# A change to a kernel

A Trainium2 kernel in raw Bass. Each change is traced through the code before it is run; then its result is given, and at the end why.

## The inputs

From the reference program:

~~~python
kernel_name = 'mk_flamingo_gated_d1_seqx_r2_c77b94'
~~~

The reference program's inputs, by name, type and shape:

~~~text
x: float32 [2, 2048, 512]
ctx_1024: float32 [2, 77, 512]
g_xattn: float32 [1]
g_ffn: float32 [1]
L0_xattn_Wq: float32 [512, 512]
L0_xattn_Wk: float32 [512, 512]
L0_xattn_Wv: float32 [512, 512]
L0_xattn_Wo: float32 [512, 512]
L0_ffn_w_gate: int32 [1536, 512]
L0_ffn_w_up: int32 [1536, 512]
L0_ffn_w_down: int32 [512, 1536]
~~~

## The kernel

This version passes the check below. Parts that the changes do not touch are left out, as marked.

~~~python
import concourse.bass as bass
from concourse import mybir
from contextlib import ExitStack
def flamingo_gated_block(
    nc: bass.Bass,
    x: bass.AP,
    ctx_t: bass.AP,
    g_xattn: bass.AP,
    g_ffn: bass.AP,
    wq_t: bass.AP,
    wk_t: bass.AP,
    wv_t: bass.AP,
# ... lines 13 to 18 left out
):
# ... lines 20 to 23 left out
    P = 128
    B, SQ, D = x.shape
    SK = ctx_t.shape[1] // B
    HID = w_gate_t.shape[1]
    H, HD = 16, 32
    SCALE = HD ** -0.5
    NEG = -1e9
    EPS = 1e-5
    W_SCALE = 1.0 / 127.0
    KD = D // P
    TT = 4
    TB = TT * P
    NB = B * SQ // TB
    BPB = SQ // TB
    HG = P // HD
    G = H // HG
    GK = HG * SK
    UH = H // 2
# ... lines 42 to 45 left out
    x_f = x.rearrange("b s d -> (b s) d").rearrange("(n t p) d -> n p t d", p=P, t=TT)
    out_f = out.rearrange("b s d -> (b s) d").rearrange("(n t p) d -> n p t d", p=P, t=TT)
    mid_f = x_mid.rearrange("(n t p) d -> n p t d", p=P, t=TT)
    def t_base(n):
        return 4 + 16 * n
    V_AT = 4 + 4
    M_Q1 = V_AT + 6
    def m_base(n):
        return M_Q1 + 4 + 12 * (n - 1) - (4 if isinstance(n, int) and n == NB else 0)
    def h_base(n):
        return 8 + 8 * (n - 1)
    T_P2 = t_base(NB - 1) + 12
    M_LAST = m_base(NB)
    M_P2 = M_LAST + 8
    H_LAST = h_base(NB - 1) + 4
    ctx = ExitStack()
    with ctx:
        def sb(name, shape, dt=f32, where=ctx):
            return where.enter_context(nc.sbuf_tensor(name, shape, dt))
        def sem(name):
            return ctx.enter_context(nc.semaphore(name))
# ... lines 67 to 70 left out
        gate_ffn = sb("gate_ffn", [P, 1])
        bn = sb("bn", [P, TT, 6])
        mv = sb("mv", [P, TT, 2])
        rstd = sb("rstd", [P, TT])
        nmean = sb("nmean", [P, TT])
        half = sb("half", [P, TT])
        mx = sb("mx", [P, 2, H])
        nmx = sb("nmx", [P, 2, UH])
        den = sb("den", [P, 2, H])
        rden = sb("rden", [P, 2, H])
        raw = sb("raw", [P, 3, KD, P * 2], i32)
        with ExitStack() as a1:
            wq = sb("wq", [P, 2, KD, D], f32r, a1)
            xT = sb("xT", [P, 2, KD, TB], f32r, a1)
            x_ln = sb("x_ln", [P, TT, D], f32, a1)
            wv_stage = sb("wv_stage", [P, KD, D], f32, a1)
        w_gu = sb("w_gu", [P, KD, 2 * HID], f32r)
        with ExitStack() as b1:
            qT = sb("qT", [P, 2, G, TB], f32r, b1)
            K = sb("K", [P, 2, B, G, GK], f32r, b1)
            e = sb("e", [P, 2, H, SK], f32, b1)
        with ExitStack() as b2:
            x2 = sb("x2", [P, 2, TT, D], f32, b2)
            xh = sb("xh", [P, TT, D], f32, b2)
            xT2 = sb("xT2", [P, 2, KD, TB], f32r, b2)
# ... lines 96 to 116 left out
        aT = sb("aT", [P, 2, G, TB], f32r)
        wo = sb("wo", [P, 2, KD, D], f32r)
        x_res = sb("x_res", [P, TT, D])
        psum = ctx.enter_context(nc.psum_tensor("psum", [P, 8, 512], f32))
        s_bank = [psum[:, 0:2, :], psum[:, 2:4, :]]
        t_bank = [psum[:, 4, :], psum[:, 5, :]]
        m_bank = [psum[:, 6, :], psum[:, 7, :]]
# ... lines 124 to 130 left out
        ctx_in, rep_in = sem("ctx_in"), sem("rep_in")
        w_hi = sem("w_hi")
# ... lines 133 to 139 stand in the diff
        rstd_ready = sem("rstd_ready")
        x_normed = sem("x_normed")
        dve_passed, pool_passed = sem("dve_passed"), sem("pool_passed")
        t_full, t_hi, t_free = sem("t_full"), sem("t_hi"), sem("t_free")
        m_full, m_hi, m_free = sem("m_full"), sem("m_hi"), sem("m_free")
        s0_full, s1_full = sem("s0_full"), sem("s1_full")
        mx0_done, mx1_done = sem("mx0_done"), sem("mx1_done")
        s0_shifted = sem("s0_shifted")
# ... lines 148 to 155 stand in the diff
        raw_used = sem("raw_used")
        x2_in = [sem(f"x2_in{i}") for i in range(2)]
        bn2_done, stats2_ready = sem("bn2_done"), sem("stats2_ready")
        var2_eps, rstd2_ready = sem("var2_eps"), sem("rstd2_ready")
        x2_normed = sem("x2_normed")
# ... lines 161 to 164 left out
        def raw_parts():
            gate = w_gate_t.rearrange("(k p) h -> p k h", p=P)
            up = w_up_t.rearrange("(k p) h -> p k h", p=P)
            down = w_down_t.rearrange("(k p) d -> p k d", p=P)
            parts = []
            for m in range(MH):
                c = slice(m * P, (m + 1) * P)
                parts.append(([(gate[:, :, c], slice(0, P)), (up[:, :, c], slice(P, 2 * P))],
                              w_gu[:, :, 2 * P * m:2 * P * (m + 1)]))
            for m in range(0, MH, 2):
                parts.append(([(down[:, m:m + 2, :], None)], w_d[:, m:m + 2, :]))
            return parts
        PARTS = raw_parts()
        block = ctx.enter_context(nc.Block())
        @block.sync
# ... lines 180 to 192 stand in the diff
                    sp.wait_ge(m_free, m_base(n) + 5 + t)
# ... lines 194 to 200 stand in the diff
            sp.dma_start(wv_stage[:, :, :], wv_t.rearrange("(k p) n -> p k n", p=P)).then_inc(wv_in, 16)
            ctx_p = ctx_t.rearrange("(k p) (b s) -> p k b s", p=P, b=B)
            for j in range(HG):
                for b in range(B):
                    sp.dma_start(ctx_rep[:, :, b, j * SK:(j + 1) * SK], ctx_p[:, :, b, :]).then_inc(rep_in, 16)
            sp.dma_start(wo_stage[:, :, :], wo_t.rearrange("(k p) n -> p k n", p=P)).then_inc(wo_in, 16)
# ... lines 207 to 216 stand in the diff
                srcs, _ = PARTS[i]
                for src, cols in srcs:
                    if cols is None:
                        dst = raw[:, i % 3].rearrange("p k c -> p (k c)").rearrange("p (m d) -> p m d", d=D)
# ... lines 221 to 239 stand in the diff
                    sp.wait_ge(m_free, M_P2 + 4 * n + t + 1)
                    sp.dma_start(out_f[n, :, t, :], x2[:, slot, t, :]).then_inc(out_done[slot], 16)
            with sp.Fori(0, NB // 2 - 1) as i:
                for s in range(2):
                    store(2 * i + s, s)
                    sp.wait_ge(out_done[s], 64 * i + 64)
                    load_mid(2 * i + s + 2, s)
            for s in range(2):
                store(NB - 2 + s, s)
            for s in range(2):
                sp.wait_ge(out_done[s], 64 * (NB // 2))
        @block.gpsimd
        def _(pool):
            steps = [0]
            def step(ins):
                steps[0] += 1
                ins.then_inc(const_step, 1)
                pool.wait_ge(const_step, steps[0])
            def select(t, pattern, base, channel, fill, op):
                step(nc.gpsimd.affine_select(out=t, in_=t, compare_op=op, fill=fill, base=base,
                                             pattern=pattern, channel_multiplier=channel))
            nc.gpsimd.memset(half[:, :], -0.5).then_inc(half_ready, 1)
            step(nc.gpsimd.memset(ident[:, :], 0.0))
            select(ident[:, :], [[-1, P]], 0, 1, 1.0, ALU.not_equal)
            def normalise(n):
                pool.wait_ge(stats_ready, 4 * n + 4)
                pool.sem_inc(pool_passed, 1)
                nc.gpsimd.tensor_scalar(rstd[:, :], mv[:, :, 1], 1.0, EPS, ALU.mult, ALU.add).then_inc(var_eps, 1)
                nc.gpsimd.tensor_scalar(nmean[:, :], mv[:, :, 0], -1.0, 0.0, ALU.mult, ALU.add).then_inc(var_eps, 1)
                pool.wait_ge(var_eps, 2 * n + 2)
                nc.gpsimd.tensor_tensor(rstd[:, :], rstd[:, :], half[:, :], ALU.pow).then_inc(rstd_ready, 1)
                pool.wait_ge(rstd_ready, n + 1)
                pool.sem_inc(pool_passed, 1)
                for t in range(TT):
# ... lines 274 to 283 stand in the diff
            select(k_mask[:, :, :], [[-HD, HG], [0, SK]], 0, 1, 0.0, ALU.is_ge)
            select(k_mask[:, :, :], [[HD, HG], [0, SK]], HD - 1, -1, 0.0, ALU.is_ge)
            step(nc.gpsimd.memset(v_mask[:, :, :, :], 1.0))
            for c in range(3):
                m = v_mask[:, c]
                select(m, [[-SK, HG], [0, HD]], CS[c], 1, 0.0, ALU.is_ge)
                select(m, [[SK, HG], [0, HD]], SK - 1 - CS[c], -1, 0.0, ALU.is_ge)
            select(v_mask[:, 2], [[0, HG], [0, HD]], -(2 * CH - CS[2]), 1, 0.0, ALU.is_ge)
# ... lines 292 to 306 stand in the diff
                got[i % 3] += 16 * len(srcs)
                pool.wait_ge(raw_in[i % 3], got[i % 3])
# ... lines 309 to 311 left out
                nc.gpsimd.tensor_copy(dst, src).then_inc(raw_used, 1)
            pool.wait_ge(m_full, m_base(NB - 1))
# ... lines 314 to 333 stand in the diff
                if left:
                    convert(left.pop(0))
                if m == 6:
                    rstd2(1)
            with pool.Fori(1, NB - 1) as n:
                for m in range(MH):
                    h_low(n, m)
                    if m == 6:
                        rstd2(n + 1)
            for m in range(MH):
                h_low(NB - 1, m)
        @block.scalar
        def _(act):
# ... lines 347 to 357 left out
            def t_high(i, slot, dst, src_rows=P):
                act.wait_ge(t_full, i + 1)
                src = t_bank[slot % 2][0:src_rows, :].rearrange("p (c n) -> p c n", c=4)
                nc.scalar.activation(dst, src, ACT.Copy).then_inc(t_hi, 1)
            def x_high(i, t, dst=None):
                t_high(i, t, (xT if dst is None else dst)[:, 0, :, t * P:(t + 1) * P])
            def p_high(n, t, r, at):
                t_high(t_base(n) + at, at, pT[0:CH, 0, 4 * r:4 * r + 4, t * P:(t + 1) * P], CH)
            def m_high(i, slot, dst):
                act.wait_ge(m_full, i + 1)
                nc.scalar.activation(dst, m_bank[slot % 2][:, :], ACT.Copy).then_inc(m_hi, 1)
            def exp0(n, t):
# ... lines 370 to 381 stand in the diff
            for m in range(G):
                for b in range(B):
                    i = B * m + b
                    kv_high(i, K[:, 0, b, m, :], k_full[:, i % 2].rearrange("p h k -> p (h k)"))
            for m in range(G):
# ... lines 387 to 440 stand in the diff
                nc.scalar.activation(th[:, m % 2, :], psum[:, 2 * (m % 2), :], ACT.Tanh, scale=0.5 * W_SCALE)\
# ... lines 442 to 445 left out
            def ffn(n, more):
# ... lines 447 to 451 left out
                if more:
                    for t in range(TT):
                        x_high(T_P2 + 4 * n + 4 + t, t, xT2)
            ffn(0, True)
            with act.Fori(1, NB - 1) as n:
                ffn(n, True)
            ffn(NB - 1, False)
# ... lines 459 to 465 stand in the diff
                nc.vector.bn_aggr(mv[:, t, :], bn[:, t, :]).then_inc(stats_ready, 1)
# ... lines 467 to 469 left out
            def t_low(i, slot, dst, hi, rows=P):
                dve.wait_ge(t_hi, i + 1)
                src = t_bank[slot % 2][0:rows, :].rearrange("p (c n) -> p c n", c=4)
                nc.vector.tensor_tensor(dst, src, hi.bitcast(f32), ALU.subtract).then_inc(t_free, 1)
            def x_low(i, t, of=None):
                of = xT if of is None else of
                c = slice(t * P, (t + 1) * P)
                t_low(i, t, of[:, 1, :, c], of[:, 0, :, c])
            def p_low(n, t, r, at):
                c = slice(t * P, (t + 1) * P)
                rr = slice(4 * r, 4 * r + 4)
                t_low(t_base(n) + at, at, pT[0:CH, 1, rr, c], pT[0:CH, 0, rr, c], CH)
            def m_low(hi_count, slot, dst, hi):
                dve.wait_ge(m_hi, hi_count)
                nc.vector.tensor_tensor(dst, m_bank[slot % 2][:, :], hi.bitcast(f32), ALU.subtract)\
                    .then_inc(m_free, 1)
            def v_low(n, m):
                m_low(h_base(n) + m + 1, m, aT[:, 1, m, :], aT[:, 0, m, :])
            def q_low(hi_count, m):
                m_low(hi_count, m, qT[:, 1, m, :], qT[:, 0, m, :])
            def unit(u):
                return s_bank[u][:, :, 0:GK].rearrange("p g (h k) -> p g h k", h=HG)
            def shift(n, t):
                dve.wait_ge(s0_full, 4 * n + t + 1)
                nc.vector.reduce_max(mx[:, t % 2, 0:UH], unit(0), AX.X).then_inc(mx0_done, 1)
                dve.wait_ge(mx0_done, 4 * n + t + 1)
                for g in range(2):
                    last = nc.vector.tensor_tensor(
                        e[:, t % 2, g * HG:(g + 1) * HG, :], unit(0)[:, g],
                        mx[:, t % 2, g * HG:(g + 1) * HG].unsqueeze(2).to_broadcast([P, HG, SK]), ALU.subtract)
                last.then_inc(s0_shifted, 1)
                dve.wait_ge(s1_full, 4 * n + t + 1)
                nc.vector.reduce_max(mx[:, t % 2, UH:H], unit(1), AX.X).then_inc(mx1_done, 1)
                dve.wait_ge(mx1_done, 4 * n + t + 1)
                nc.vector.tensor_scalar(nmx[:, t % 2, :], mx[:, t % 2, UH:H], -SCALE, None, ALU.mult)\
# ... lines 505 to 519 stand in the diff
                nc.vector.scalar_tensor_tensor(x_res[:, t, :], m_bank[t % 2][:, :], gate_t[:, 0:1], x_res[:, t, :],
                                               ALU.mult, ALU.add).then_inc(m_free, 1)
            for t in range(TT):
                stats(0, t)
            split_lo(1, wq[:, 1], wq_stage[:, :, :], wq[:, 0])
            for t in range(TT):
                x_low(t, t)
            dve.wait_ge(const_step, 5)
            for m in range(G):
                dve.wait_ge(m_full, m + 1)
                for b in range(B):
                    i = B * m + b
                    full = k_full[:, i % 2]
                    nc.vector.tensor_tensor(
                        full, m_bank[m % 2][:, b * SK:(b + 1) * SK].unsqueeze(1).to_broadcast([P, HG, SK]),
                        k_mask[:, :, :], ALU.mult).then_inc(kv_full, 1)
# ... lines 536 to 539 left out
                low.then_inc(m_free, 1)
            for m in range(G):
                q_low(m + 1, m)
            split_lo(2, wo[:, 1], wo_stage[:, :, :], wo[:, 0])
# ... lines 544 to 554 stand in the diff
                        i = G * B + c
                        dve.wait_ge(m_full, V_AT + c + 1)
                        nc.vector.tensor_tensor(
                            full, m_bank[c % 2][0:CH, :].rearrange("p (m n) -> p m n", m=G),
                            v_mask[0:CH, c % 3].rearrange("p h d -> p (h d)").unsqueeze(1).to_broadcast([CH, G, P]),
                            ALU.mult).then_inc(kv_full, 1)
                        dve.wait_ge(kv_full, i + 1)
                        dve.wait_ge(kv_hi, i + 1)
# ... lines 563 to 633 stand in the diff
                nc.vector.bn_stats(bn[:, t, :], x2[:, slot, t, :]).then_inc(bn2_done, 1)
                dve.wait_ge(bn2_done, 4 * n + t + 1)
                dve.sem_inc(dve_passed, 1)
                nc.vector.bn_aggr(mv[:, t, :], bn[:, t, :]).then_inc(stats2_ready, 1)
            def normalise2(n, slot):
                dve.wait_ge(rstd2_ready, n + 1)
                for t in range(TT):
                    nc.vector.tensor_scalar(xh[:, t, :], x2[:, slot, t, :], mv[:, t, 0:1], rstd[:, t:t + 1],
                                            ALU.subtract, ALU.mult).then_inc(x2_normed, 1)
            def hidden(n, m):
                dve.wait_ge(tanh_done, MH * n + m + 1)
                nc.vector.scalar_tensor_tensor(th[:, m % 2, :], th[:, m % 2, :], 1.0, psum[:, 2 * (m % 2), :],
                                               ALU.add, ALU.mult).then_inc(silu_done, 1)
# ... lines 647 to 650 left out
                else:
# ... lines 652 to 662 stand in the diff
                    if more and 2 <= m < 2 + TT:
# ... lines 664 to 678 stand in the diff
                ffn(2 * i + 1, 1, 16 * i + 32, True)
                ffn(2 * i + 2, 0, 16 * i + 32, True)
            ffn(NB - 1, 1, 0, False)
        @block.tensor
        def _(pe):
            def product(dst, terms):
                for j, (stat, mov) in enumerate(terms):
# ... lines 686 to 688 left out
            def t_wait(i, always=False):
                if always or not (isinstance(i, int) and i < 2):
                    pe.wait_ge(t_free, i - 1)
            def m_wait(i):
                if not (isinstance(i, int) and i < 2):
                    pe.wait_ge(m_free, i - 1)
            def transpose_x(i, t, normed, ready, src):
                pe.wait_ge(ready, normed)
                t_wait(i)
                for k in range(KD):
                    last = nc.tensor.transpose(t_bank[t % 2][:, k * P:(k + 1) * P], src[:, t, k * P:(k + 1) * P],
# ... lines 700 to 707 stand in the diff
                    g, c = divmod(4 * r + j, 3)
                    last = nc.tensor.transpose(t_bank[at % 2][0:CH, j * P:(j + 1) * P],
                                               rows[:, g * GK + CS[c]:g * GK + CS[c] + CH], ident[:, :])
                last.then_inc(t_full, 1)
            def query(i, m):
                m_wait(i)
# ... lines 714 to 721 stand in the diff
                        m = 2 * u + g
                        terms = [(qT[:, a, m, t * P:(t + 1) * P], K[:, c, b, m, :]) for a, c in CROSS]
                        if masked:
                            terms.append((ident[:, :], causal[:, :, :].rearrange("p h k -> p (h k)")))
                        last = product(s_bank[u][:, g, 0:GK], terms)
                    last.then_inc((s0_full, s1_full)[u], 1)
            def values(i, m, b, split):
                pe.wait_ge(t_free, split)
                m_wait(i)
                product(m_bank[m % 2][:, :],
                        [(V[0:CH, a, b, 3 * m + c, :], pT[0:CH, d, 3 * m + c, :]) for c in range(3) for a, d in CROSS]
                        ).then_inc(m_full, 1)
            def project(i, t):
                m_wait(i)
                product(m_bank[t % 2][:, :],
                        [(aT[:, a, m, t * P:(t + 1) * P], wo[:, c, m, :]) for m in range(G) for a, c in CROSS]
                        ).then_inc(m_full, 1)
            pe.wait_ge(const_step, 2)
            for t in range(TT):
                transpose_x(t, t, t + 1, x_normed, x_ln)
            pe.wait_ge(ctx_in, 16)
            pe.wait_ge(wk_in, 16)
            for m in range(G):
                m_wait(m)
                product(m_bank[m % 2][:, 0:B * SK],
                        [(wk_stage[:, k, m * P:(m + 1) * P], ctx_stage[:, k, :]) for k in range(KD)]
                        ).then_inc(m_full, 1)
            pe.wait_ge(w_split, 1)
            pe.wait_ge(t_free, 4)
            for m in range(G):
                query(4 + m, m)
            pe.wait_ge(consts_ready, 1)
# ... lines 754 to 761 stand in the diff
                    for c in range(3 * B):
                        m_wait(V_AT + c)
                        product(m_bank[c % 2][0:CH, :],
# ... lines 765 to 815 stand in the diff
                    step(b * BPB, b, b - 1, True, False, True)
                with pe.Fori(b * BPB + 1, (b + 1) * BPB - (b == B - 1)) as n:
                    step(n, b, b, False, False, True)
# ... lines 819 to 827 stand in the diff
                        pe.wait_ge(gu_free, MH * n + m - 1)
                else:
                    pe.wait_ge(gu_free, MH * n + m - 1)
                if weights is not None:
                    pe.wait_ge(raw_used, weights)
                for j in range(2):
                    c = (2 * m + j) * P
                    last = product(psum[:, 2 * (m % 2) + j, :],
                                   [(w_gu[:, k, c:c + P], xT2[:, a, k, :]) for k in range(KD) for a in range(2)])
                last.then_inc(gu_full, 1)
            def down(n, t):
                m_wait(M_P2 + 4 * n + t)
                terms = [(hT[:, a, m, t * P:(t + 1) * P], w_d[:, m, :]) for m in range(MH) for a in range(2)]
                for j, (stat, mov) in enumerate(terms):
                    if t == 0 and j % 2 == 0:
                        pe.wait_ge(h_lo, MH * n + j // 2 + 1)
                    last = nc.tensor.matmul(m_bank[t % 2][:, :], stat, mov, start=(j == 0), stop=(j == len(terms) - 1))
                last.then_inc(m_full, 1)
            def ffn(n, more, first=False):
# ... lines 847 to 861 stand in the diff
            ffn(NB - 1, False)
# ... lines 863 to 886 left out
~~~

## The check

Each version is built for the chip and then run in the instruction-level simulator with its race detector on. The run must end, and the outputs must be finite and agree with the reference within bounds. A version can fail by a data race, a semaphore race, a deadlock, NaN or inf, wrong values, a read of memory that it has not written, or a refusal by the build. The simulator fills memory that was never written with NaN and refuses most reads of bytes that still belong to an earlier tile.

## Change 1, to the kernel above

~~~diff
--- before.py
+++ after.py
@@ -133,7 +133,7 @@
         w_split = sem("w_split")
         kv_full = sem("kv_full")
         kv_hi = sem("kv_hi")
-        x_in = sem("x_in")
+        x_in = [sem(f"x_in{t}") for t in range(TT)]
         bn_done = sem("bn_done")
         stats_ready = sem("stats_ready")
         var_eps = sem("var_eps")
@@ -148,8 +148,8 @@
         nmx_ready = sem("nmx_ready")
         exp0_done, exp1_done = sem("exp0_done"), sem("exp1_done")
         sum_done = sem("sum_done")
-        rden_ready = sem("rden_ready")
-        p_ready = sem("p_ready")
+        rden0_ready, rden1_ready = sem("rden0_ready"), sem("rden1_ready")
+        p0_ready, p1_ready = sem("p0_ready"), sem("p1_ready")
         res_in = [sem(f"res_in{t}") for t in range(TT)]
         mid_out = [sem(f"mid_out{t}") for t in range(TT)]
         raw_in = [sem(f"raw_in{i}") for i in range(3)]
@@ -180,13 +180,16 @@
         def _(sp):
             def load_x(n, first=False):
                 if not first:
-                    sp.wait_ge(t_full, t_base(n - 2) + 10)
-                sp.dma_start(x_ln[:, :, :], x_f[n]).then_inc(x_in, 16)
-            def residual(n, first=False, between={}):
+                    sp.wait_ge(t_full, t_base(n - 2) + 4)
+                for t in range(TT):
+                    sp.dma_start(x_ln[:, t, :], x_f[n, :, t, :]).then_inc(x_in[t], 16)
+            def residual(n, first=False, ahead=False, between={}):
                 for t in range(TT):
                     if not first:
                         sp.wait_ge(mid_out[t], 16 * (n - 1))
                     sp.dma_start(x_res[:, t, :], x_f[n - 1, :, t, :]).then_inc(res_in[t], 16)
+                if ahead:
+                    load_x(n + 2)
                 for i in between.get(-1, []):
                     fetch(i)
                 for t in range(TT):
@@ -194,7 +197,7 @@
                     sp.dma_start(mid_f[n - 1, :, t, :], x_res[:, t, :]).then_inc(mid_out[t], 16)
                     for i in between.get(t, []):
                         fetch(i)
-            sp.dma_start(x_ln[:, :, :], x_f[0]).then_inc(x_in, 16)
+            load_x(0, first=True)
             sp.dma_start(wq_stage[:, :, :], wq_t.rearrange("(k p) n -> p k n", p=P)).then_inc(wq_in, 16)
             sp.dma_start(ctx_stage[:, :, :], ctx_t.rearrange("(k p) n -> p k n", p=P)).then_inc(ctx_in, 16)
             sp.dma_start(wk_stage[:, :, :], wk_t.rearrange("(k p) n -> p k n", p=P)).then_inc(wk_in, 16)
@@ -207,10 +210,10 @@
             sp.wait_ge(t_full, 4)
             load_x(1, first=True)
             load_x(2)
-            residual(1, first=True)
-            with sp.Fori(2, NB - 1) as n:
-                load_x(n + 1)
-                residual(n)
+            residual(1, first=True, ahead=True)
+            with sp.Fori(2, NB - 2) as n:
+                residual(n, ahead=True)
+            residual(NB - 2)
             def fetch(i):
                 if i >= 3:
                     sp.wait_ge(raw_used, i - 2)
@@ -221,19 +224,16 @@
                     else:
                         dst = raw[:, i % 3, :, cols]
                     sp.dma_start(dst, src).then_inc(raw_in[i % 3], 16)
+            def load_mid(n, slot):
+                sp.dma_start(x2[:, slot], mid_f[n]).then_inc(x2_in[slot], 16)
             for i in range(3):
                 fetch(i)
             residual(NB - 1, between={1: [3], 3: [4]})
-            residual(NB, between={-1: [5, 6]})
-            def load_mid(n, slot):
-                sp.dma_start(x2[:, slot], mid_f[n]).then_inc(x2_in[slot], 16)
-            for t in range(TT):
-                sp.wait_ge(mid_out[t], 16 * NB)
-            sp.wait_ge(p_ready, 4 * NB)
-            sp.wait_ge(t_full, T_P2)
+            sp.wait_ge(s1_full, 4 * NB)
             load_mid(0, 0)
             load_mid(1, 1)
-            for i in range(7, len(PARTS)):
+            residual(NB, between={-1: [5, 6], 1: [7], 3: [8]})
+            for i in range(9, len(PARTS)):
                 fetch(i)
             def store(n, slot):
                 for t in range(TT):
@@ -274,10 +274,12 @@
                     nc.gpsimd.tensor_scalar(x_ln[:, t, :], x_ln[:, t, :], nmean[:, t:t + 1], rstd[:, t:t + 1],
                                             ALU.add, ALU.mult).then_inc(x_normed, 1)
             def probabilities(n, t):
-                pool.wait_ge(rden_ready, 4 * n + t + 1)
-                nc.gpsimd.tensor_tensor(e[:, t % 2], e[:, t % 2],
-                                        rden[:, t % 2, :].unsqueeze(2).to_broadcast([P, H, SK]),
-                                        ALU.mult).then_inc(p_ready, 1)
+                for u, (rden_ready, p_ready) in enumerate(((rden0_ready, p0_ready), (rden1_ready, p1_ready))):
+                    hs = slice(u * UH, (u + 1) * UH)
+                    pool.wait_ge(rden_ready, 4 * n + t + 1)
+                    nc.gpsimd.tensor_tensor(e[:, t % 2, hs], e[:, t % 2, hs],
+                                            rden[:, t % 2, hs].unsqueeze(2).to_broadcast([P, UH, SK]),
+                                            ALU.mult).then_inc(p_ready, 1)
             pool.wait_ge(half_ready, 1)
             normalise(0)
             step(nc.gpsimd.memset(k_mask[:, :, :], 1.0))
@@ -292,15 +294,22 @@
             step(nc.gpsimd.memset(causal[:, :, :], 0.0))
             nc.gpsimd.affine_select(out=causal[:, :, :], in_=causal[:, :, :], compare_op=ALU.is_ge, fill=NEG, base=0,
                                     pattern=[[0, HG], [-1, SK]], channel_multiplier=1).then_inc(consts_ready, 1)
-            probabilities(0, 0)
             normalise(1)
-            for t in range(1, TT):
+            for t in range(TT):
                 probabilities(0, t)
-            with pool.Fori(1, NB - 1) as n:
-                probabilities(n, 0)
-                normalise(n + 1)
-                for t in range(1, TT):
+            normalise(2)
+            with pool.Fori(1, NB - 2) as n:
+                for t in range(TT):
                     probabilities(n, t)
+                normalise(n + 2)
+            for t in range(TT):
+                probabilities(NB - 2, t)
+            def rstd2(n):
+                pool.wait_ge(stats2_ready, 4 * n + 4)
+                pool.sem_inc(pool_passed, 1)
+                nc.gpsimd.tensor_scalar(rstd[:, :], mv[:, :, 1], 1.0, EPS, ALU.mult, ALU.add).then_inc(var2_eps, 1)
+                pool.wait_ge(var2_eps, n + 1)
+                nc.gpsimd.tensor_tensor(rstd[:, :], rstd[:, :], half[:, :], ALU.pow).then_inc(rstd2_ready, 1)
             got = [0, 0, 0]
             def convert(i):
                 srcs, dst = PARTS[i]
@@ -314,20 +323,14 @@
             for t in range(TT):
                 probabilities(NB - 1, t)
                 convert(t)
+            rstd2(0)
             for i in range(TT, MH):
                 convert(i)
             pool.wait_ge(m_full, M_LAST + 4)
-            def rstd2(n):
-                pool.wait_ge(stats2_ready, 4 * n + 4)
-                pool.sem_inc(pool_passed, 1)
-                nc.gpsimd.tensor_scalar(rstd[:, :], mv[:, :, 1], 1.0, EPS, ALU.mult, ALU.add).then_inc(var2_eps, 1)
-                pool.wait_ge(var2_eps, n + 1)
-                nc.gpsimd.tensor_tensor(rstd[:, :], rstd[:, :], half[:, :], ALU.pow).then_inc(rstd2_ready, 1)
             def h_low(n, m):
                 pool.wait_ge(h_hi, MH * n + m + 1)
                 nc.gpsimd.tensor_tensor(hT[:, 1, m, :], hid[:, m % 2, :], hT[:, 0, m, :].bitcast(f32),
                                         ALU.subtract).then_inc(h_lo, 1)
-            rstd2(0)
             left = list(range(MH, len(PARTS)))
             for m in range(MH):
                 h_low(0, m)
@@ -370,12 +373,14 @@
                 act.wait_ge(s0_shifted, 4 * n + t + 1)
                 nc.scalar.activation(e[:, t % 2, 0:UH, :], e[:, t % 2, 0:UH, :], ACT.Exp, scale=SCALE)\
                     .then_inc(exp0_done, 1)
-            def exp1(n, t):
+            def exp1(n, t, between=None):
                 act.wait_ge(nmx_ready, 4 * n + t + 1)
                 for h in range(UH):
                     last = nc.scalar.activation(
                         e[:, t % 2, UH + h, :], s_bank[1][:, h // HG, (h % HG) * SK:(h % HG + 1) * SK], ACT.Exp,
                         bias=nmx[:, t % 2, h:h + 1], scale=SCALE, accum_out=den[:, t % 2, UH + h:UH + h + 1])
+                    if h == UH // 2 - 1 and between is not None:
+                        between()
                 last.then_inc(exp1_done, 1)
             for t in range(TT):
                 x_high(t, t)
@@ -387,54 +392,56 @@
                 m_high(4 + m, m, qT[:, 0, m, :])
             split_hi(16, wo_in, wo[:, 0], wo_stage[:, :, :])
             def step(n, values, query):
+                pt_at = 4 if query else 0
+                def p(t, r):
+                    p_high(n, t, r, pt_at + 3 * t + r)
                 exp0(n, 0)
                 if values == "first":
                     for c in range(3 * B):
                         kv_high(G * B + c, V[0:CH, 0, c // 3, :, :].rearrange("p (m c) n -> p m c n", c=3)[:, :, c % 3, :],
                                 v_full[0:CH, c % 2])
                     exp1(n, 0)
+                    for t in range(TT):
+                        x_high(t_base(n) + t, t)
                 else:
-                    m_high(m_base(n), 0, aT[:, 0, 0, :])
-                    exp1(n, 0)
-                    for m in range(1, G):
+                    def weighted(m):
                         m_high(m_base(n) + m, m, aT[:, 0, m, :])
+                        if query:
+                            x_high(t_base(n) + m, m)
+                    weighted(0)
+                    exp1(n, 0, lambda: weighted(1))
+                    weighted(2)
+                    weighted(3)
                 for t in (1, 2):
+                    p(t - 1, 0)
                     exp0(n, t)
-                    p_high(n, t - 1, 0, 3 * t - 3)
+                    p(t - 1, 1)
                     exp1(n, t)
-                    p_high(n, t - 1, 1, 3 * t - 2)
-                    p_high(n, t - 1, 2, 3 * t - 1)
-                at = 6
-                if query:
-                    for t in range(3):
-                        x_high(t_base(n) + 6 + t, t)
+                    p(t - 1, 2)
+                q_at = (m_base(n) + 8) if values != "first" else M_Q1
+                def q(m):
+                    if query:
+                        m_high(q_at + m, m, qT[:, 0, m, :])
+                p(2, 0)
                 exp0(n, 3)
-                if query:
-                    x_high(t_base(n) + 9, 3)
-                    at = 10
-                exp1(n, 3)
-                q_at = (m_base(n) + 8) if values != "first" else M_Q1
-                p_high(n, 2, 0, at)
-                if query:
-                    m_high(q_at, 0, qT[:, 0, 0, :])
-                p_high(n, 2, 1, at + 1)
-                if query:
-                    m_high(q_at + 1, 1, qT[:, 0, 1, :])
-                p_high(n, 2, 2, at + 2)
-                if query:
-                    m_high(q_at + 2, 2, qT[:, 0, 2, :])
-                p_high(n, 3, 0, at + 3)
-                p_high(n, 3, 1, at + 4)
-                if query:
-                    m_high(q_at + 3, 3, qT[:, 0, 3, :])
-                p_high(n, 3, 2, at + 5)
+                p(2, 1)
+                exp1(n, 3, lambda: q(0))
+                p(2, 2)
+                q(1)
+                q(2)
+                p(3, 0)
+                q(3)
+                p(3, 1)
+                p(3, 2)
             step(0, "first", True)
             with act.Fori(1, NB - 1) as n:
                 step(n, "loop", True)
             step(NB - 1, "loop", False)
             for m in range(G):
                 m_high(M_LAST + m, m, aT[:, 0, m, :])
-            for t in range(TT):
+                if m >= 2:
+                    x_high(T_P2 + m - 2, m - 2, xT2)
+            for t in (2, 3):
                 x_high(T_P2 + t, t, xT2)
             def tanh_gate(n, m):
                 act.wait_ge(gu_full, MH * n + m + 1)
@@ -459,7 +466,7 @@
         @block.vector
         def _(dve):
             def stats(n, t):
-                dve.wait_ge(x_in, 16 * n + 16) if t == 0 else None
+                dve.wait_ge(x_in[t], 16 * n + 16)
                 nc.vector.bn_stats(bn[:, t, :], x_ln[:, t, :]).then_inc(bn_done, 1)
                 dve.wait_ge(bn_done, 4 * n + t + 1)
                 dve.sem_inc(dve_passed, 1)
@@ -505,15 +512,17 @@
                     .then_inc(nmx_ready, 1)
             def slot_free(n, t, query):
                 if t >= 2:
-                    dve.wait_ge(t_full, t_base(n) + 3 * (t - 1))
+                    dve.wait_ge(t_full, t_base(n) + (4 if query else 0) + 3 * (t - 1))
                 else:
                     dve.wait_ge(t_full, t_base(n) - 3 + 3 * t)
-            def denominators(n, t):
+            def denominator0(n, t):
                 dve.wait_ge(exp0_done, 4 * n + t + 1)
                 nc.vector.reduce_sum(den[:, t % 2, 0:UH], e[:, t % 2, 0:UH, :], AX.X).then_inc(sum_done, 1)
                 dve.wait_ge(sum_done, 4 * n + t + 1)
+                nc.vector.reciprocal(rden[:, t % 2, 0:UH], den[:, t % 2, 0:UH]).then_inc(rden0_ready, 1)
+            def denominator1(n, t):
                 dve.wait_ge(exp1_done, 4 * n + t + 1)
-                nc.vector.reciprocal(rden[:, t % 2, :], den[:, t % 2, :]).then_inc(rden_ready, 1)
+                nc.vector.reciprocal(rden[:, t % 2, UH:H], den[:, t % 2, UH:H]).then_inc(rden1_ready, 1)
             def residual(n, t):
                 dve.wait_ge(m_full, m_base(n) + 5 + t)
                 dve.wait_ge(res_in[t], 16 * n)
@@ -544,11 +553,21 @@
             dve.wait_ge(gates_tanh, 1)
             nc.vector.tensor_scalar(gate_ffn[:, :], gate_t[:, 1:2], 0.5 * W_SCALE ** 3, None, ALU.mult)\
                 .then_inc(gate_ready, 1)
-            def step(n, values, query):
-                slot = (lambda t: None) if values == "first" else (lambda t: slot_free(n, t, query))
-                slot(0)
+            def step(n, values, query, ahead):
+                first = values == "first"
+                pt_at = 4 if query else 0
+                def p(t, r):
+                    p_low(n, t, r, pt_at + 3 * t + r)
+                def res(t):
+                    if not first:
+                        residual(n, t)
+                def st(t):
+                    if ahead:
+                        stats(n + 2, t)
+                if not first:
+                    slot_free(n, 0, query)
                 shift(n, 0)
-                if values == "first":
+                if first:
                     dve.wait_ge(consts_ready, 1)
                     for c in range(3 * B):
                         full = v_full[0:CH, c % 2]
@@ -563,71 +582,66 @@
                         lo, hi = (V[0:CH, q, c // 3].rearrange("p (m c) n -> p m c n", c=3)[:, :, c % 3, :]
                                   for q in (1, 0))
                         nc.vector.tensor_tensor(lo, full, hi.bitcast(f32), ALU.subtract).then_inc(m_free, 1)
+                    denominator0(n, 0)
+                    denominator1(n, 0)
                     for t in range(TT):
-                        stats(n + 1, t)
-                    denominators(n, 0)
+                        x_low(t_base(n) + t, t)
                 else:
                     for m in range(G):
                         v_low(n, m)
                         if query:
-                            stats(n + 1, m)
+                            x_low(t_base(n) + m, m)
+                        if m == 0:
+                            denominator0(n, 0)
                         if m == 1:
-                            denominators(n, 0)
-                slot(1)
+                            denominator1(n, 0)
+                    slot_free(n, 1, query)
                 shift(n, 1)
-                p_low(n, 0, 0, 0)
-                p_low(n, 0, 1, 1)
-                if values != "first":
-                    residual(n, 0)
-                p_low(n, 0, 2, 2)
-                denominators(n, 1)
-                if values != "first":
-                    residual(n, 1)
+                p(0, 0)
+                denominator0(n, 1)
+                p(0, 1)
+                res(0)
+                denominator1(n, 1)
+                p(0, 2)
+                st(0)
+                res(1)
                 slot_free(n, 2, query)
                 shift(n, 2)
-                p_low(n, 1, 0, 3)
-                p_low(n, 1, 1, 4)
-                if values != "first":
-                    residual(n, 2)
-                p_low(n, 1, 2, 5)
-                if query:
-                    x_low(t_base(n) + 6, 0)
-                denominators(n, 2)
-                if values != "first":
-                    residual(n, 3)
-                at = 6
-                if query:
-                    x_low(t_base(n) + 7, 1)
-                    x_low(t_base(n) + 8, 2)
-                    at = 10
+                p(1, 0)
+                denominator0(n, 2)
+                p(1, 1)
+                res(2)
+                denominator1(n, 2)
+                p(1, 2)
+                st(1)
+                res(3)
                 slot_free(n, 3, query)
                 shift(n, 3)
-                if query:
-                    x_low(t_base(n) + 9, 3)
-                q_at = (h_base(n) + 5) if values != "first" else 5
-                p_low(n, 2, 0, at)
-                if query:
-                    q_low(q_at, 0)
-                p_low(n, 2, 1, at + 1)
-                denominators(n, 3)
-                if query:
-                    q_low(q_at + 1, 1)
-                p_low(n, 2, 2, at + 2)
-                if query:
-                    q_low(q_at + 2, 2)
-                p_low(n, 3, 0, at + 3)
-                p_low(n, 3, 1, at + 4)
-                if query:
-                    q_low(q_at + 3, 3)
-                p_low(n, 3, 2, at + 5)
-            step(0, "first", True)
-            with dve.Fori(1, NB - 1) as n:
-                step(n, "loop", True)
-            step(NB - 1, "loop", False)
-            for m in range(G):
-                m_low(H_LAST + m + 1, m, aT[:, 1, m, :], aT[:, 0, m, :])
+                q_at = (h_base(n) + 5) if not first else 5
+                def q(m):
+                    if query:
+                        q_low(q_at + m, m)
+                p(2, 0)
+                denominator0(n, 3)
+                p(2, 1)
+                st(2)
+                q(0)
+                denominator1(n, 3)
+                p(2, 2)
+                st(3)
+                q(1)
+                q(2)
+                p(3, 0)
+                q(3)
+                p(3, 1)
+                p(3, 2)
             for t in range(TT):
-                residual(NB, t)
+                stats(1, t)
+            step(0, "first", True, True)
+            with dve.Fori(1, NB - 2) as n:
+                step(n, "loop", True, True)
+            step(NB - 2, "loop", True, False)
+            step(NB - 1, "loop", False, False)
             def stats2(n, slot, t, arrived):
                 if t == 0:
                     dve.wait_ge(x2_in[slot], arrived)
@@ -652,11 +666,10 @@
                     dve.wait_ge(h_lo, MH * n + m - 1)
                 nc.vector.tensor_tensor(hid[:, m % 2, :], th[:, m % 2, :], psum[:, 2 * (m % 2) + 1, :], ALU.mult)\
                     .then_inc(gu_free, 1)
-            def result(n, slot):
-                for t in range(TT):
-                    dve.wait_ge(m_full, M_P2 + 4 * n + t + 1)
-                    nc.vector.scalar_tensor_tensor(x2[:, slot, t, :], m_bank[t % 2][:, :], gate_ffn[:, 0:1],
-                                                   x2[:, slot, t, :], ALU.mult, ALU.add).then_inc(m_free, 1)
+            def result(n, slot, t):
+                dve.wait_ge(m_full, M_P2 + 4 * n + t + 1)
+                nc.vector.scalar_tensor_tensor(x2[:, slot, t, :], m_bank[t % 2][:, :], gate_ffn[:, 0:1],
+                                               x2[:, slot, t, :], ALU.mult, ALU.add).then_inc(m_free, 1)
             def ffn(n, slot, arrived, more):
                 for m in range(MH):
                     hidden(n, m)
@@ -664,15 +677,29 @@
                         stats2(n + 1, 1 - slot, m - 2, arrived)
                     if more and m == 8:
                         normalise2(n + 1, 1 - slot)
-                if more:
-                    for t in range(TT):
+                for t in (0, 1):
+                    if more:
                         x_low(T_P2 + 4 * n + 4 + t, t, xT2)
-                result(n, slot)
+                result(n, slot, 0)
+                for t in (2, 3):
+                    if more:
+                        x_low(T_P2 + 4 * n + 4 + t, t, xT2)
+                for t in range(1, TT):
+                    result(n, slot, t)
             for t in range(TT):
                 stats2(0, 0, t, 16)
-            normalise2(0, 0)
-            for t in range(TT):
-                x_low(T_P2 + t, t, xT2)
+            for m in range(G):
+                m_low(H_LAST + m + 1, m, aT[:, 1, m, :], aT[:, 0, m, :])
+                if m == 0:
+                    normalise2(0, 0)
+                if m >= 2:
+                    x_low(T_P2 + m - 2, m - 2, xT2)
+            residual(NB, 0)
+            x_low(T_P2 + 2, 2, xT2)
+            residual(NB, 1)
+            x_low(T_P2 + 3, 3, xT2)
+            residual(NB, 2)
+            residual(NB, 3)
             dve.wait_ge(gate_ready, 1)
             ffn(0, 0, 16, True)
             with dve.Fori(0, NB // 2 - 1) as i:
@@ -700,8 +727,8 @@
                                                ident[:, :])
                 last.then_inc(t_full, 1)
             def transpose_p(n, t, r, at):
-                if r == 0:
-                    pe.wait_ge(p_ready, 4 * n + t + 1)
+                if r < 2:
+                    pe.wait_ge((p0_ready, p1_ready)[r], 4 * n + t + 1)
                 t_wait(t_base(n) + at)
                 rows = e[:, t % 2].rearrange("p h k -> p (h k)")
                 for j in range(4):
@@ -714,8 +741,10 @@
                 product(m_bank[m % 2][:, :],
                         [(wq[:, a, k, m * P:(m + 1) * P], xT[:, c, k, :]) for k in range(KD) for a, c in CROSS]
                         ).then_inc(m_full, 1)
-            def scores(n, t, b, masked):
+            def scores(n, t, b, masked, rows=None):
                 for u in range(2):
+                    if rows is not None:
+                        pe.wait_ge(m_free, rows[u])
                     if not (isinstance(n, int) and n == 0 and t == 0):
                         pe.wait_ge((s0_shifted, exp1_done)[u], 4 * n + t)
                     for g in range(2):
@@ -754,8 +783,19 @@
             def step(n, b, b_before, masked, first, more):
                 base = None if first else m_base(n)
                 q_at = M_Q1 if first else base + 8
-                pe.wait_ge(m_free, 8 if first else (m_base(n)))
-                scores(n, 0, b, masked)
+                pt_at = 4 if more else 0
+                def p(t, r):
+                    transpose_p(n, t, r, pt_at + 3 * t + r)
+                def xt(t):
+                    if more:
+                        transpose_x(t_base(n) + t, t, 4 * n + 5 + t, x_normed, x_ln)
+                def o(t):
+                    if not first:
+                        project(base + 4 + t, t)
+                def q(m):
+                    if more:
+                        query(q_at + m, m)
+                scores(n, 0, b, masked, (8, 8) if first else (m_base(n) - 2, m_base(n)))
                 if first:
                     pe.wait_ge(wv_in, 16)
                     pe.wait_ge(rep_in, 16 * HG * B)
@@ -765,51 +805,39 @@
                                 [(ctx_rep[:, k, c // 3, CS[c % 3]:CS[c % 3] + CH], wv_stage[:, k, :])
                                  for k in range(KD)]).then_inc(m_full, 1)
                     pe.wait_ge(w_split, 2)
+                    for t in range(TT):
+                        xt(t)
                 else:
                     for m in range(G):
                         values(base + m, m, b_before, t_base(n) - 2 + min(m, 2))
+                        xt(m)
                 scores(n, 1, b, False)
-                transpose_p(n, 0, 0, 0)
-                transpose_p(n, 0, 1, 1)
+                p(0, 0)
+                p(0, 1)
                 if not first:
                     pe.wait_ge(m_free, base + 4)
-                    project(base + 4, 0)
-                transpose_p(n, 0, 2, 2)
-                if not first:
-                    project(base + 5, 1)
+                o(0)
+                p(0, 2)
+                o(1)
                 scores(n, 2, b, False)
-                transpose_p(n, 1, 0, 3)
-                transpose_p(n, 1, 1, 4)
-                if not first:
-                    project(base + 6, 2)
-                transpose_p(n, 1, 2, 5)
-                at = 6
+                p(1, 0)
+                p(1, 1)
+                o(2)
+                p(1, 2)
+                o(3)
+                scores(n, 3, b, False)
+                p(2, 0)
+                p(2, 1)
                 if more:
-                    transpose_x(t_base(n) + 6, 0, 4 * n + 5, x_normed, x_ln)
-                if not first:
-                    project(base + 7, 3)
-                if more:
-                    transpose_x(t_base(n) + 7, 1, 4 * n + 6, x_normed, x_ln)
-                    transpose_x(t_base(n) + 8, 2, 4 * n + 7, x_normed, x_ln)
-                scores(n, 3, b, False)
-                if more:
-                    transpose_x(t_base(n) + 9, 3, 4 * n + 8, x_normed, x_ln)
-                    at = 10
-                transpose_p(n, 2, 0, at)
-                if more:
-                    pe.wait_ge(t_free, t_base(n) + 10)
-                    query(q_at, 0)
-                transpose_p(n, 2, 1, at + 1)
-                if more:
-                    query(q_at + 1, 1)
-                transpose_p(n, 2, 2, at + 2)
-                if more:
-                    query(q_at + 2, 2)
-                transpose_p(n, 3, 0, at + 3)
-                transpose_p(n, 3, 1, at + 4)
-                if more:
-                    query(q_at + 3, 3)
-                transpose_p(n, 3, 2, at + 5)
+                    pe.wait_ge(t_free, t_base(n) + 4)
+                q(0)
+                p(2, 2)
+                q(1)
+                q(2)
+                p(3, 0)
+                q(3)
+                p(3, 1)
+                p(3, 2)
             step(0, 0, 0, True, True, True)
             for b in range(B):
                 if b:
@@ -819,9 +847,13 @@
             step(NB - 1, B - 1, B - 1, False, False, False)
             for m in range(G):
                 values(M_LAST + m, m, B - 1, T_P2 - 2 + min(m, 2))
+            for t in (0, 1):
+                transpose_x(T_P2 + t, t, t + 1, x2_normed, xh)
             pe.wait_ge(m_free, M_LAST + 4)
             for t in range(TT):
                 project(M_LAST + 4 + t, t)
+                if t < 2:
+                    transpose_x(T_P2 + 2 + t, 2 + t, 3 + t, x2_normed, xh)
             def gate_up(n, m, weights=None):
                 if m < 2:
                     if not (isinstance(n, int) and n == 0):
@@ -847,15 +879,18 @@
                 pe.wait_ge(t_free, T_P2 + 4 * n + 4)
                 for m in range(MH):
                     gate_up(n, m, m + 1 if first else None)
-                if more:
-                    for t in range(TT):
+                def xt(t):
+                    if more:
                         transpose_x(T_P2 + 4 * n + 4 + t, t, 4 * n + 5 + t, x2_normed, xh)
+                xt(0)
+                xt(1)
                 if first:
                     pe.wait_ge(raw_used, len(PARTS))
-                for t in range(TT):
+                down(n, 0)
+                xt(2)
+                xt(3)
+                for t in range(1, TT):
                     down(n, t)
-            for t in range(TT):
-                transpose_x(T_P2 + t, t, t + 1, x2_normed, xh)
             ffn(0, True, True)
             with pe.Fori(1, NB - 1) as n:
                 ffn(n, True)
~~~

### Trace

1. The diff, hunk by hunk:
- `x_in` becomes four semaphores; `rden_ready` and `p_ready` split into halves 0 and 1.
- SP: `load_x` waits `t_base(n - 2) + 4` and loads per t; `residual` gains `ahead`; the loop shortens to `NB - 2`.
- SP tail: the waits on `mid_out[t]` at `16 * NB`, `p_ready` and `t_full` go; `load_mid(0)` and `load_mid(1)` follow `s1_full >= 4 * NB` and precede `residual(NB)`.
- Pool: `probabilities` by halves, `normalise` two blocks ahead, `rstd2(0)` earlier.
- Act, DVE, PE: x slots move to `t_base(n) + 0..3`, p slots to +4..15; denominators split; the tail and `ffn` are reordered.

2. x loads. `load_x(1)` follows `t_full >= 4`, and `load_x(2)` follows `t_full >= 8`, which is block 1 transposed in step 0. `residual(1, ahead=True)` loads 3, and the loop's last trip n = NB-3 loads NB-1. Transposes of block n+1 use slots `t_base(n) + t`, so count `t_base(n) + 4` says that x_ln has been read. They follow `x_normed`, hence stats and normalise too. Each `x_in[t]` gets 16 per block, matching `16 * n + 16`. DVE takes stats for 1 before step 0 and n+2 up to NB-1; Pool normalises 1, 2, then 3..NB-1. The counts agree.

3. Can the e slots be overwritten early? `slot_free` at t = 2 in a query step waits `t_base(n) + 4 + 3`, the three `p(0, r)` in slots 4, 5, 6. At t = 3 it is +10, through `p(1, 2)`. At t = 0 it is `t_base(n) - 3`, leaving only the previous `p(3, *)`; at t = 1 those are done as well. In the last step `pt_at` is 0 and the counts 3 and 6 fit. Per step 4 + 12 = 16 slots, and every slot's parity matches its `t_bank`.

4. Do the split probabilities cover what PE reads? With `divmod(4 * r + j, 3)`, r = 0 reads groups 0, 0, 0, 1, which are heads 0..7, under `p0_ready`. r = 1 reads groups 1, 1, 2, 2 and adds `p1_ready`. r = 2 follows on PE. The rden halves are written after `sum_done` and `exp1_done` respectively, and their previous readers ended before the transposes that `slot_free` counted.

5. Scores with `rows = (m_base(n) - 2, m_base(n))`: the last four m slots before `m_base(n)` are q(0..3). Unit 0 reads qT groups 0 and 1, ready at -2; unit 1 reads 2 and 3. Query writes come after `scores(n, 3)` on PE, so overwriting qT is ordered by `m_full`. No bank is rewritten before `s0_shifted` or `exp1_done`.

6. Does a middle step cycle? Act does weighted(0) with x 0, then half of exp1, weighted(1) with x 1, and the rest. DVE does v 0, x 0, `denominator0`, v 1, x 1, `denominator1`, which needs exp1 complete; exp1 needs nothing from PE that stands after values(1) and xt(1). PE values(1) needs no denominator of this step. Later, `exp1(n, 3, lambda: q(0))` needs query 0, which PE issues after p(2, 1) with `t_free >= t_base(n) + 4`. DVE runs q(0) before `denominator1(n, 3)`, so the order fits. In step 0 `normalise(1)` precedes all probabilities, as xt requires.

7. The tail. `rstd2(0)` on Pool waits stats2 of block 0, which waits `x2_in[0]`, which SP issues after `residual(NB - 1)`. Inside that, `fetch(3)` and `fetch(4)` need `raw_used` 1 and 2, from convert 0 and 1, already before `rstd2(0)`. `convert(3)` needs only fetch 3. In `residual(NB)`, fetches 7 and 8 need 5 and 6 converts, whose data are fetches 4 and 5. PE does values 0..3, transposes 0 and 1, project 0, transpose 2, project 1, transpose 3; DVE and Act take compatible orders. No cycle shows.

8. Aliases. x2 reuses the start of b1. With D = 512 and G = 4, qT is 2·4·512·4 = 16384 bytes and x2 is 2·4·512·4 = 16384 bytes, so x2 covers only qT. The final score at `s1_full = 4 * NB` closes its reads. xh lies over K, and its write follows the same wait through `x2_in` and `rstd2_ready`. xT2 may reach e, but `x_high(T_P2 + ...)` waits for a transpose issued after all the p transposes.

9. `ffn`: PE does xt 0, xt 1, down 0, xt 2, xt 3, down 1..3; DVE does x 0, x 1, result 0, x 2, x 3, results 1..3. Act only needs the x transposes in order. Both sides advance.

10. The removed `mid_out` waits: what still covers the DRAM traffic? The block written by `residual(n)` is `mid_f[n - 1]`. `residual(NB - 1)` waits `mid_out[t] >= 16 * (NB - 2)`, so blocks 0..NB-3 have landed. Taking NB = 8 as an example, `load_mid(0)` and `load_mid(1)` are covered. `residual(NB)` waits `16 * (NB - 1)`, covering block NB-2.

11. The last block: `sp.dma_start(mid_f[n - 1, :, t, :], x_res[:, t, :]).then_inc(mid_out[t], 16)` at n = NB brings each semaphore to `16 * NB`. Only the deleted loop waited for that value. The last trip of the store loop, s = 1, runs `load_mid(NB - 1, 1)` after `sp.wait_ge(out_done[s], 64 * i + 64)`. That semaphore counts stores to `out_f`, not writes to `mid_f`. Does another printed wait imply it? The m_free waits say that DVE wrote x_res and x2, before or independently of the mid store's completion. `raw_in` waits concern other DMAs. None of these is a wait on `mid_out[t]` itself.

12. Does the SP queue itself order the two? The Trainium skill's DMA page says that two DMAs on the same queue are not ordered for a read after write, and only the full completion increment shows that data landed. So the queue alone does not order the write of `mid_f[NB - 1]` and its read, although many microseconds separate them. Values are likely right in practice.

13. Weighing: SBUF, PSUM and semaphore counts close in the printed lines. The remaining doubt is the DRAM read after write on `x_mid`'s last block. The forecast is a data race report; the doubt is whether the detector treats DMAs of one queue as ordered.

Verdict before the run: it fails with a data race (chance of passing: 36 in 100).

### Result

The version passed the check.

## Why change 1 passed

A near version deadlocked:

~~~text
DeadlockException: Deadlock detected!
simulate(): machine quiescent with 49 timeline(s) still parked — deadlock:
  core 0 I-1117: parked on SemWait { wait: SyncWait { sync_type: semaphore, id: 127, ant_name: Some("t_full"), wait_mode: sem_ge_imm, wait_value: Some(129), wait_reg: None }, receive_overhead_ns: 8 }
  core 0 I-2080: parked on SemWait { wait: SyncWait { sync_type: semaphore, id: 163, ant_name: Some("rstd2_ready"), wait_mode: sem_ge_imm, wait_value: Some(1), wait_reg: None }, receive_overhead_ns: 7 }
[cut]
~~~

From that version to this one:

~~~diff
--- before.py
+++ after.py
@@ -305,4 +305,10 @@
             for t in range(TT):
                 probabilities(NB - 2, t)
+            def rstd2(n):
+                pool.wait_ge(stats2_ready, 4 * n + 4)
+                pool.sem_inc(pool_passed, 1)
+                nc.gpsimd.tensor_scalar(rstd[:, :], mv[:, :, 1], 1.0, EPS, ALU.mult, ALU.add).then_inc(var2_eps, 1)
+                pool.wait_ge(var2_eps, n + 1)
+                nc.gpsimd.tensor_tensor(rstd[:, :], rstd[:, :], half[:, :], ALU.pow).then_inc(rstd2_ready, 1)
             got = [0, 0, 0]
             def convert(i):
@@ -318,18 +324,12 @@
                 probabilities(NB - 1, t)
                 convert(t)
+            rstd2(0)
             for i in range(TT, MH):
                 convert(i)
             pool.wait_ge(m_full, M_LAST + 4)
-            def rstd2(n):
-                pool.wait_ge(stats2_ready, 4 * n + 4)
-                pool.sem_inc(pool_passed, 1)
-                nc.gpsimd.tensor_scalar(rstd[:, :], mv[:, :, 1], 1.0, EPS, ALU.mult, ALU.add).then_inc(var2_eps, 1)
-                pool.wait_ge(var2_eps, n + 1)
-                nc.gpsimd.tensor_tensor(rstd[:, :], rstd[:, :], half[:, :], ALU.pow).then_inc(rstd2_ready, 1)
             def h_low(n, m):
                 pool.wait_ge(h_hi, MH * n + m + 1)
                 nc.gpsimd.tensor_tensor(hT[:, 1, m, :], hid[:, m % 2, :], hT[:, 0, m, :].bitcast(f32),
                                         ALU.subtract).then_inc(h_lo, 1)
-            rstd2(0)
             left = list(range(MH, len(PARTS)))
             for m in range(MH):
~~~

The riskiest place is the start of the tail. DVE now runs `normalise2(0, 0)` right after `m_low` for m = 0, and it waits `rstd2_ready >= 1`. In the near version Pool reached `rstd2(0)` only after `pool.wait_ge(m_full, M_LAST + 4)`.

That closes a cycle. The fourth `m_full` comes from `values(M_LAST + 3, ...)`, whose `m_wait` needs `m_free >= M_LAST + 2`. That count needs DVE's `m_low` for m = 1, which stands behind `normalise2`, and `normalise2` waits for Pool.

The message fits. One timeline is parked on `rstd2_ready` at 1. The other waits for `t_full` 129, which with NB = 8 is T_P2 + 1, the first `x_high` of the Act tail. PE cannot reach that transpose past values 3. The cut message does not show the Pool and PE waits, so those two are likely.

Here `rstd2(0)` follows `probabilities(NB - 1, 3)` and `convert(3)`, before the `m_full` wait. Its input needs only `load_mid(0, 0)`, which SP issues before `residual(NB)`. `fetch(3)` and `fetch(4)` need only converts 0 and 1.

The deciding rule comes from the code: each engine passes its waits in program order. The message confirms it.

The trace in hindsight. Step 13 forecast a race report from steps 10 to 12, and named as its doubt whether the detector treats DMAs of one queue as ordered. The forecast was wrong: the checker reported no race, and the printed text does not show why.

The missing wait itself is real in the printed lines. `mid_out[t]` at `16 * NB` is no longer awaited before `load_mid(NB - 1, 1)`, and the Trainium skill's DMA page says that a shared queue does not order a read after a write. The passing version still lacks this wait. Harm on the chip is not run.

Step 7 asked about `rstd2(0)` and correctly cleared SP's side. It then wrote "DVE and Act take compatible orders" without setting `if m == 0: normalise2(0, 0)` against `pool.wait_ge(m_full, M_LAST + 4)`. Following `m_wait` for values 3 would have shown that Pool's new position is what avoids the cycle.

To carry over. When a consumer's wait is moved between two bank releases, check that its producer on the other engine does not stand behind a count that needs the later release. A missing wait on a DMA's own completion is a chip risk by the skill page, unless a wait for the full count of a later DMA of the same queue over the same engines covers it: by that page each engine's increment lands only after its earlier writes.
